# A change to a kernel

A Trainium2 kernel in raw Bass. Each change is traced through the code before it is run; then its result is given, and at the end why.

## The inputs

From the reference program:

~~~python
kernel_name = 'mk_recurrent_d1_jaxref_r8_69c168'
~~~

The reference program's inputs, by name, type and shape:

~~~text
L0_attn_x: float32 [8, 256, 128]
L0_attn_Wq: float32 [128, 128]
L0_attn_Wk: float32 [128, 128]
L0_attn_Wv: float32 [128, 128]
L0_attn_Wp: float32 [128, 128]
L0_attn_bp: float32 [128]
L0_attn_conv_w: float32 [128, 3]
L0_attn_conv_b: float32 [128]
L0_ffn_Wqkv: float32 [6, 128, 3072]
L0_ffn_q_scale: float32 [6, 64]
L0_ffn_k_scale: float32 [6, 64]
L0_ffn_Wo: float32 [6, 1024, 128]
L0_ffn_ln_g: float32 [6, 128]
L0_ffn_ln_b: float32 [6, 128]
L0_ffn_W1: float32 [6, 128, 682]
L0_ffn_b1: float32 [6, 682]
L0_ffn_W2: float32 [6, 341, 128]
L0_ffn_b2: float32 [6, 128]
~~~

## The kernel

This version passes the check below. Parts that the changes do not touch are left out, as marked.

~~~python
from contextlib import ExitStack
import numpy as np
import concourse.bass as bass
from concourse import mybir
F32 = mybir.dt.float32
F32R = mybir.dt.float32r
BF16 = mybir.dt.bfloat16
ALU = mybir.AluOpType
ACT = mybir.ActivationFunctionType
AX = mybir.AxisListType.X
P = 128
BATCHES, TOKENS, DIM = 8, 256, 128
DEPTH, HEADS, HEAD, WINDOW = 6, 16, 64, 32
INNER = HEADS * HEAD
FF = DIM * 4 * 2 // 3
QK_SCALE = 8.0
ALL = BATCHES * TOKENS
TILES = TOKENS // P
OCTET = 8 * HEAD
PAIRS = OCTET // P
CHUNKS = INNER // P
UNITS = 4
STEPS = DEPTH * BATCHES
LAG = 3
SLICES = 8
SLICE = 3 * INNER // SLICES
FF_ROWS = [min(P, FF - P * i) for i in range((FF + P - 1) // P)]
FF_N = len(FF_ROWS)
MASKED = -1.0e30
SHIFTED = TOKENS + 1
PADDED = TOKENS + 2
NORMS = 16 + TILES
SQ_SCALE = 2.0 ** 16
LN_EPS = 1e-5
LINEAR_HEAD = DIM // HEADS
TWO = 2 * TOKENS
TWOS = BATCHES // 2
TWO_TILES = TWO // P
STATE = DIM + HEADS
def build(nc, x, wq, wk, wv, wp, bp, conv_w, conv_b, wqkv, q_scale, k_scale, wo, ln_g, ln_b, w1, b1, w2,
          rotary, masks, eye, head_block, out):
    with ExitStack() as ctx:
        def sb(name, shape, dt=F32):
            return ctx.enter_context(nc.sbuf_tensor(name, shape, dt))
        def bank(name):
            return ctx.enter_context(nc.psum_tensor(name, [P, 512], F32))
        def sem(name):
            return ctx.enter_context(nc.semaphore(name))
# ... lines 49 to 102 left out
        mask_f = qk[:, 0].rearrange("p a b -> p (a b)")
        squared = squares[:].rearrange("p a b -> p (a b)")
        q_feat, k_feat = qk_rot[:, 0], qk_rot[:, 1]
        q_exp, k_exp = q_t[:, 0], q_t[:, 1]
# ... lines 107 to 114 left out
        w1_early = [staged[l % 2][:, 2 * FF * (l // 2):2 * FF * (l // 2 + 1)] for l in range(DEPTH)]
        ps_q, ps_k, ps_v, ps_qs, ps_tk, ps_po, ps_a, ps_f = (
            bank(n) for n in ("ps_q", "ps_k", "ps_v", "ps_qs", "ps_tk", "ps_po", "ps_a", "ps_f"))
        x_loaded = [sem(f"x_loaded_{p}") for p in range(TWOS)]
        eye_loaded, linear_loaded, table_loaded, mask_loaded = (
# ... lines 120 to 136 left out
        x_ready, xs_rounded, xs_ready = sem("x_ready"), sem("xs_rounded"), sem("xs_ready")
        q_done, k_done, v_done = sem("q_done"), sem("k_done"), sem("v_done")
        tq_done, tk_done, pt_done, s_done, o_done = sem("tq_done"), sem("tk_done"), sem("pt_done"), sem("s_done"), sem("o_done")
        wo_half_done, wo_done, mean_done, var_done, ff1_done, ff2_done = sem("wo_half_done"), sem("wo_done"), sem("mean_done"), sem("var_done"), sem("ff1_done"), sem("ff2_done")
        rstd_done = sem("rstd_done")
        q_squared, k_squared, v_copied, q_turned, k_turned, p_turned, exp_done, attn_copied = (
            sem(n) for n in ("q_squared", "k_squared", "v_copied", "q_turned", "k_turned", "p_turned", "exp_done", "attn_copied"))
        ssq_logged, rn_started, ln_squared, ff1_copied, gelu_done, silu_exp = (
            sem(n) for n in ("ssq_logged", "rn_started", "ln_squared", "ff1_copied", "gelu_done", "silu_exp"))
        q_scaled, k_scaled, ssq_done, ssq_clamped, rn_step, rnorm_done = (
            sem(n) for n in ("q_scaled", "k_scaled", "ssq_done", "ssq_clamped", "rn_step", "rnorm_done"))
        max_done, sub_done, sum_done, inv_done = sem("max_done"), sem("sub_done"), sem("sum_done"), sem("inv_done")
        mid_done, centered, var_ready, xn_ready, ff_mixed, final, final_step = (
            sem(n) for n in ("mid_done", "centered", "var_ready", "xn_ready", "ff_mixed", "final", "final_step"))
        q_added, k_added, q_normed, k_normed, p_normed = (
            sem(n) for n in ("q_added", "k_added", "q_normed", "k_normed", "p_normed"))
        def live(u):
            return not isinstance(u, int) or 0 <= u < UNITS * STEPS
        def live_batch(m):
            return not isinstance(m, int) or 0 <= m < STEPS
        def normed(n, j):
            return live(UNITS * n + j) or (j == 1 and live_batch(n - 2))
        def norms_before(n, j):
            u = UNITS * n + j
            return u if live(u) else UNITS * STEPS + n - STEPS
        def wait(eng, s, value):
            if not isinstance(value, int) or value > 0:
                eng.wait_ge(s, value)
        def columns(m):
            if isinstance(m, int):
                return slice(m % BATCHES * TOKENS, m % BATCHES * TOKENS + TOKENS)
            return bass.ds(m % BATCHES * TOKENS, TOKENS)
        def two(p):
            return slice(TWO * p, TWO * p + TWO)
        def by_tile(t):
            return t.rearrange("p (t c) -> p t c", c=P)
        def batch_of(m):
            return m % BATCHES if isinstance(m, int) else bass.ds(m % BATCHES, 1)
        def state(m, rows=slice(0, P), cols=slice(0, SHIFTED)):
            if isinstance(m, int):
                return x_run[rows, m % BATCHES, cols]
            return x_run[rows, bass.ds(m % BATCHES, 1), cols].rearrange("p a b -> p (a b)")
        def middle(m, cols=slice(0, SHIFTED)):
            if isinstance(m, int):
                return x_mid[:, m % 2, cols]
            return x_mid[:, bass.ds(m % 2, 1), cols].rearrange("p a b -> p (a b)")
        def span(start, size):
            return slice(start, start + size) if isinstance(start, int) else bass.ds(start, size)
        def iterations(eng, body, last_layer_differs=False):
            for n in range(LAG):
                body(n)
            if last_layer_differs:
                with eng.Fori(LAG, (DEPTH - 1) * BATCHES) as n:
                    body(n)
                with eng.Fori((DEPTH - 1) * BATCHES, STEPS - 1) as n:
                    body(n, True)
                body(STEPS - 1)
            else:
                with eng.Fori(LAG, STEPS) as n:
                    body(n)
            for n in range(STEPS, STEPS + LAG):
                body(n)
        silu_e = squares[:].rearrange("p a b -> p (a b)")
        def silu_at(n, j):
            if not isinstance(n, int) or n < STEPS:
                return []
            slot = UNITS * (n - STEPS) + j
            if 1 <= slot < BATCHES:
                return [slot - 1]
            return [BATCHES - 1] if slot == UNITS * (LAG - 1) + 2 else []
        block = ctx.enter_context(nc.Block())
        @block.sync
        def _(sp):
# ... lines 210 to 224 left out
            def layer_of(t, l):
                return t[l] if isinstance(l, int) else t[bass.ds(l, 1)].rearrange("a p c -> (a p) c")
            def load_wo(l, h):
                wait(sp, (wo_half_done, wo_done)[h], BATCHES * l)
                cols = slice(h * CHUNKS // 2 * DIM, (h + 1) * CHUNKS // 2 * DIM)
                sp.dma_start(wo_sb[:].rearrange("p c d -> p (c d)")[:, cols],
                             (wo[l] if isinstance(l, int) else layer_of(wo, l))[:, cols]).then_inc(wo_loaded[h], 16)
            def load_w1(l):
                wait(sp, ff1_done, FF_N * BATCHES * l)
                sp.dma_start(w1_sb[:], layer_of(w1, l)).then_inc(w1_loaded, 16)
            def load_w2(l):
                wait(sp, ff2_done, BATCHES * l)
                sp.dma_start(w2_sb[:].rearrange("p c d -> p (c d)"), layer_of(w2, l)).then_inc(w2_loaded, 16)
            def shift_v(n, j):
                wait(sp, v_copied, UNITS * n + j + 1)
                sp.dma_start(v_back[WINDOW:P, j, :], v_own[0:P - WINDOW, j, :]).then_inc(v_shifted[j], 16)
                if j % 2:
                    sp.dma_start(v_back[0:WINDOW, j, :], v_own[P - WINDOW:P, j - 1, :]).then_inc(v_shifted[j], 16)
# ... lines 243 to 255 left out
            def body(n, b=3, l=0, slices=True):
                if slices:
                    load_slice(n + SLICES)
                for j in range(UNITS):
                    shift_v(n, j)
                    if b == 0 and j >= 2:
                        load_wo(l, j - 2)
                    if b == 2 and j == 0:
                        load_w1(l)
                    if b == 2 and j == 2:
                        load_w2(l)
# ... lines 267 to 287 left out
        def _(pool):
# ... lines 289 to 306 left out
            def passed():
                nc.gpsimd.sem_inc(pool_passed, 1)
            def split_slice(k):
                raw = w_raw[:, span(k % 2 * SLICE, SLICE)]
                to = span(k % (2 * SLICES) * SLICE, SLICE)
                pool.wait_ge(raw_loaded, k * 16 + 16)
                passed()
                nc.gpsimd.tensor_copy(w_hi[:, to], raw).then_inc(w_rounded, 1)
                pool.wait_ge(w_rounded, k + 1)
                passed()
                nc.gpsimd.tensor_tensor(w_lo[:, to], raw, w_hi[:, to].bitcast(F32), ALU.subtract).then_inc(w_split, 1)
            for k in range(SLICES):
                split_slice(k)
            def heads(t):
                return t.rearrange("p (h d) -> p h d", d=HEAD)
            def add_halves(u, s):
                for i, scaled, added in ((0, q_scaled, q_added), (1, k_scaled, k_added)):
                    pool.wait_ge(scaled, u + 1)
                    nc.gpsimd.tensor_tensor(qk[:, s, i, :], qk[:, s, i, :], qk_rot[:, s, i, :],
                                            ALU.add).then_inc(added, 1)
            def normalise(u, s):
                pool.wait_ge(rnorm_done, u + 1)
                for i, added, normed in ((0, q_added, q_normed), (1, k_added, k_normed)):
                    pool.wait_ge(added, u + 1)
                    nc.gpsimd.tensor_tensor(heads(qk[:, s, i, :]), heads(qk[:, s, i, :]),
                                            rnorm[:, s, 8 * i:8 * i + 8].unsqueeze(2).to_broadcast([P, 8, HEAD]),
                                            ALU.mult).then_inc(normed, 1)
            def divide(u, s):
                pool.wait_ge(inv_done, u + 1)
                nc.gpsimd.tensor_tensor(heads(prob[:, s, :]), heads(prob[:, s, :]),
                                        row_inv[:, s, :].unsqueeze(2).to_broadcast([P, 8, HEAD]),
                                        ALU.mult).then_inc(p_normed, 1)
            def ff_gate(m):
                pool.wait_ge(gelu_done, m + 1)
                wait(pool, ff2_done, m)
                nc.gpsimd.tensor_tensor(ff_m[:, 0:FF_N - 1, 1:SHIFTED], ff_a[:, 0:FF_N - 1, :], ff_g[:, 0:FF_N - 1, :], ALU.mult)
                rows = slice(0, FF_ROWS[-1])
                nc.gpsimd.tensor_tensor(ff_m[rows, FF_N - 1, 1:SHIFTED], ff_a[rows, FF_N - 1, :], ff_g[rows, FF_N - 1, :],
                                        ALU.mult).then_inc(ff_mixed, 1)
            def round_x(n):
                pool.wait_ge(x_ready, n + 1)
                wait(pool, v_done, UNITS * n)
                passed()
                nc.gpsimd.tensor_copy(xs_hi[:], state(n, cols=slice(0, TOKENS))).then_inc(xs_rounded, 1)
# ... lines 351 to 354 left out
            def clear_edges():
                pool.wait_ge(bias_done, 1)
                nc.gpsimd.memset(v_back[0:WINDOW, 0:UNITS:2, :], 0.0)
                nc.gpsimd.memset(attn_t[:, :, 0:PADDED:SHIFTED], 0.0)
            def body(n, last_layer=False):
                split = n < (DEPTH - 1) * BATCHES if isinstance(n, int) else not last_layer
                for j in range(UNITS):
                    u = UNITS * n + j
                    if live(u - 3):
                        divide(u - 3, (j - 3) % 2)
                    if live(u):
                        add_halves(u, j % 2)
                    if isinstance(n, int) and u == 0:
                        clear_edges()
                    if j == 1 and live_batch(n - 3):
                        ff_gate(n - 3)
                    if j == 2 and split:
                        wait(pool, v_done, UNITS * n)
                        split_slice(n + SLICES)
                    if j == 3 and live(UNITS * (n + 1)):
                        round_x(n + 1)
                    if live(u):
                        normalise(u, j % 2)
            round_x(0)
            iterations(pool, body, last_layer_differs=True)
        @block.tensor
        def _(pe):
            def mm(o, lhs, rhs, start, stop, **kw):
                return nc.tensor.matmul(o, lhs, rhs, start=start, stop=stop, **kw)
            pe.wait_ge(memset_done, 1)
            norm_bank = (ps_qs, ps_tk, ps_po, ps_a)
            def pre_mean_of(p):
                pe.wait_ge(x_loaded[p], 16)
                mm(norm_bank[p][:], mean_w[:], x_in[:, two(p)], True, True).then_inc(pre_mean, 1)
            def pre_var_of(p):
                pe.wait_ge(pre_squared, p + 1)
                for t in range(TWO_TILES):
                    at = TWO_TILES * p + t
                    last = mm(ps_f[:, at:at + 1], squared[:, P * at:P * at + P], mean_w[:, 0:1], True, True)
                last.then_inc(pre_var, 1)
            def pre_spread_of(p):
                if p == 0:
                    pe.wait_ge(eye_loaded, 16)
                    pe.wait_ge(pre_rstd, 1)
                for t in range(TWO_TILES):
                    at = TWO_TILES * p + t
                    last = mm(norm_bank[p][:, P * t:P * t + P], rnorm[:, 0, at:at + 1].to_broadcast([P, P]), ident[:], True, True)
                last.then_inc(pre_spread, 1)
# ... lines 403 to 411 left out
            def linear_q(p):
                if p == 0:
                    pe.wait_ge(linear_loaded, 16 * 8)
                pe.wait_ge(pre_normed, p + 1)
                wait(pe, lin_q_feat, p)
                mm(ps_q[:], wqt, s_out[:, two(p)], True, True).then_inc(lin_q, 1)
            def linear_kv(p, ps, w, kept, done):
                wait(pe, kept, p)
                for t in range(TWO_TILES):
                    at = TWO * p + P * t
                    last = mm(ps[:, P * t:P * t + P], s_out[:, at:at + P], w, True, True)
                last.then_inc(done, 1)
            def linear_read(p):
                pe.wait_ge(lin_masked, p + 1)
# ... lines 426 to 433 left out
            def linear_turn(p):
                pe.wait_ge(lin_divided, p + 1)
                wait(pe, lin_mixed, p)
                for t in range(TWO_TILES):
                    last = nc.tensor.transpose(ps_tk[:, P * t:P * t + P], read[:, P * t:P * t + P], ident[:])
                last.then_inc(lin_turned, 1)
            def linear_project(p):
                if p == 0:
                    pe.wait_ge(pre_normed, TWOS - 1)
                pe.wait_ge(lin_mixed, p + 1)
                wait(pe, lin_stored, p)
                mm(ps_po[:], wpt, mixed, True, True).then_inc(lin_out, 1)
            for p in range(TWOS):
                pre_mean_of(p)
            for p in range(TWOS):
                pre_var_of(p)
            for p in range(TWOS):
                pre_spread_of(p)
            for p in range(TWOS + 1):
                if p > 0:
                    linear_state(p - 1)
                if p < TWOS:
                    linear_q(p)
                    linear_kv(p, ps_k, wkt, lin_k_feat, lin_k)
                if p > 0:
                    linear_read(p - 1)
                if p < TWOS:
                    linear_kv(p, ps_v, wvt, lin_v_kept, lin_v)
                if p > 0:
                    linear_turn(p - 1)
                    linear_project(p - 1)
            pe.wait_ge(consts_ready, 1)
            def turn_qk(u, i, s):
                ps, normed, read, done = ((ps_qs, q_normed, sub_done, tq_done), (ps_tk, k_normed, k_turned, tk_done))[i]
                wait(pe, read, u)
                pe.wait_ge(normed, u + 1)
                for c in range(PAIRS):
                    last = nc.tensor.transpose(ps[:, P * c:P * c + P], qk[:, s, i, P * c:P * c + P], ident[:])
                last.then_inc(done, 1)
            def turn_p(u, s):
                wait(pe, attn_copied, u)
                pe.wait_ge(p_normed, u + 1)
                for c in range(PAIRS):
                    last = nc.tensor.transpose(ps_po[:, P * c:P * c + P], prob[:, s, P * c:P * c + P], ident[:])
                last.then_inc(pt_done, 1)
            def project(n, j, i, ps, free, done):
                u = UNITS * n + j
                octet, tile = j // 2, j % 2
                if j == 0 and i == 0:
                    pe.wait_ge(xs_ready, n + 1)
                    pe.wait_ge(w_split, n // BATCHES * SLICES + SLICES)
                wait(pe, free, u)
                toks = slice(P * tile, P * tile + P)
                cols = span(n // BATCHES % 2 * (3 * INNER) + i * INNER + octet * OCTET, OCTET)
                mm(ps[:], xs_hi[:, toks], w_hi[:, cols], True, False)
                mm(ps[:], xs_hi[:, toks], w_lo[:, cols], False, False)
                mm(ps[:], xs_lo[:, toks], w_hi[:, cols], False, True).then_inc(done, 1)
            def scores(u, j, s):
                octet, tile = j // 2, j % 2
                pe.wait_ge(q_turned, u + 1)
                pe.wait_ge(k_turned, u + 1)
                mm(ps_qs[:], ident_b[:], mask_b[:, tile, :], True, True)
                for c in range(PAIRS):
                    for half in range(2):
                        g = 2 * c + half
                        for odd in range(2):
                            w = 2 * half + odd
                            for head in range(2):
                                rows = slice(64 * head, 64 * head + 64)
                                at = 64 * odd + WINDOW * head
                                last = mm(ps_qs[at:at + WINDOW, 64 * g:64 * g + 64],
                                          q_t[rows, s, P * c + WINDOW * w:P * c + WINDOW * w + WINDOW],
                                          k_t[rows, octet, c, WINDOW * (4 * tile + w):WINDOW * (4 * tile + w) + 64],
                                          False, True, skip_group_check=True)
                last.then_inc(s_done, 1)
            def values(u, n, j, s):
                pe.wait_ge(p_turned, u + 1)
                pe.wait_ge(v_shifted[j], (n + 1) * (32 if j % 2 else 16))
                for c in range(PAIRS):
                    for odd in range(2):
                        for head in range(2):
                            v = v_own if odd else v_back
                            o = ps_po[64 * head:64 * head + 64, P * c:P * c + P].rearrange(
                                "p (h o q) -> p h o q", h=2, o=2)[:, :, odd, :]
# ... lines 518 to 533 left out
            def ln_mean(m):
                pe.wait_ge(mid_done, m + 1)
                mm(ps_a[:, 0:TOKENS], mean_w[:], middle(m, slice(0, TOKENS)), True, True).then_inc(mean_done, 1)
            def ln_variance(m):
                pe.wait_ge(ln_squared, m + 1)
                pe.wait_ge(centered, m + 1)
                for t in range(TILES):
                    last = mm(ps_a[:, t:t + 1], lnt[:, 0, P * t:P * t + P], mean_w[:, 0:1], True, True)
                last.then_inc(var_done, 1)
            def ln_spread(n, m):
                pe.wait_ge(rnorm_done, norms_before(n, 1) + 1)
                wait(pe, ff1_copied, FF_N * m)
                for t in range(TILES):
                    last = mm(ps_f[:, P * t:P * t + P], rnorm[:, 1, 16 + t:17 + t].to_broadcast([P, P]), ident[:], True, True)
                last.then_inc(rstd_done, 1)
            def bias_fold():
                pe.wait_ge(bias_loaded, 16 * (DEPTH + 3))
                for l in range(DEPTH):
                    for half in range(2):
                        for i, rows in enumerate(FF_ROWS):
                            at = FF_N * (2 * l + half) + i
                            last = mm(ps_a[0:rows, at:at + 1], w1_early[l][:, FF * half + P * i:FF * half + P * i + rows],
                                      lnb_sb[:, l:l + 1], True, True)
                last.then_inc(bias_done, 1)
            def ff_up(m, i):
                rows = FF_ROWS[i]
                if i == 0:
                    wait(pe, x_ready, BATCHES + m)
                    pe.wait_ge(xn_ready, m + 1)
                    pe.wait_ge(w1_loaded, m // BATCHES * 16 + 16)
                else:
                    pe.wait_ge(ff1_copied, FF_N * m + i)
                mm(ps_f[0:rows, 0:TOKENS], w1_sb[:, P * i:P * i + rows], xn[:], True, True)
                mm(ps_f[0:rows, TOKENS:2 * TOKENS], w1_sb[:, FF + P * i:FF + P * i + rows], xn[:], True, True
                   ).then_inc(ff1_done, 1)
            def ff_down(m):
                if live_batch(m + 1):
                    pe.wait_ge(xn_ready, m + 2)
                else:
                    pe.wait_ge(ff1_copied, FF_N * (m + 1))
                pe.wait_ge(ff_mixed, m + 1)
                pe.wait_ge(w2_loaded, m // BATCHES * 16 + 16)
                for i, rows in enumerate(FF_ROWS):
                    rows += i == FF_N - 1
                    for late in range(2):
                        to = slice(64 * late, 64 * late + 64)
                        last = mm(ps_f[to, 0:SHIFTED], w2_sb[0:rows, i, to], ff_m[0:rows, i, 1 - late:1 - late + SHIFTED],
                                  i == 0, i == FF_N - 1, skip_group_check=True)
                last.then_inc(ff2_done, 1)
            def body(n):
                for j in range(UNITS):
                    u = UNITS * n + j
                    for i, ps, free, done in ((0, ps_q, q_squared, q_done), (1, ps_k, k_squared, k_done)):
                        if live(u):
                            project(n, j, i, ps, free, done)
                        if live(u - 2):
                            turn_qk(u - 2, i, j % 2)
                        if i == 1 and j == 0 and live_batch(n - 2):
                            ln_mean(n - 2)
                        if i == 0 and j == 1 and live_batch(n - 2):
                            ln_variance(n - 2)
                        if i == 0 and j == 2 and live_batch(n - 2):
                            ln_spread(n, n - 2)
                        if i == 0 and j == 3 and live_batch(n - 2):
                            ff_up(n - 2, 1)
                    if isinstance(n, int) and u == 0:
                        bias_fold()
                    if live(u):
                        project(n, j, 2, ps_v, v_copied, v_done)
                    if j == 2 and live_batch(n - 3):
                        ff_down(n - 3)
                    if live(u - 3):
                        turn_p(u - 3, (j - 3) % 2)
                    if live(u - 2):
                        scores(u - 2, (j - 2) % UNITS, j % 2)
                    if j == 1 and live_batch(n - 1):
                        out_projection(n - 1, 0)
                    if j == 0 and live_batch(n - 3):
                        ff_up(n - 3, 2)
                    if j == 2 and live_batch(n - 2):
                        ff_up(n - 2, 0)
                    if j == 3 and live_batch(n - 1):
                        out_projection(n - 1, 1)
                    if live(u - 3):
                        values(u - 3, n if j >= 3 else n - 1, (j - 3) % UNITS, (j - 3) % 2)
            iterations(pe, body)
        @block.scalar
        def _(act):
            nc.scalar.preload_act_table_set("natural_log_exp_and_others")
            for dst, src in ((wqt, wq), (wkt, wk), (wvt, wv), (block_sb, head_block), (conv_sb, conv_w), (convb_sb, conv_b),
                             (wpt, wp), (bp_sb, bp)):
                act.dma_start(dst, src).then_inc(linear_loaded, 16)
            def pre_square(p):
                act.wait_ge(pre_centered, p + 1)
                nc.scalar.activation(squared[:, two(p)], s_out[:, two(p)], ACT.Square).then_inc(pre_squared, 1)
            def pre_start():
                act.wait_ge(pre_stepped, 1)
                nc.scalar.activation(ssq_ln[:, 0, 0:16], ssq_c[:, 0, 0:16], ACT.Ln).then_inc(pre_logged, 1)
                act.wait_ge(pre_logged, 1)
                nc.scalar.activation(rn_0[:, 0, 0:16], ssq_ln[:, 0, 0:16], ACT.Exp, scale=-0.5).then_inc(pre_started, 1)
            def linear_exp(p, ps, turned, e, negative, exped, feat):
                act.wait_ge(turned, p + 1)
                wait(act, feat, p)
                nc.scalar.activation(e, ps[:], ACT.Relu, scale=-1.0).then_inc(negative, 1)
                act.wait_ge(negative, p + 1)
                nc.scalar.activation(e, e, ACT.Exp, scale=-1.0).then_inc(exped, 1)
            def linear_keep_v(p):
                act.wait_ge(lin_v, p + 1)
                wait(act, lin_state, p - 1)
                nc.scalar.copy(v_feat[:, p % 2, :, 0:P], by_tile(ps_v[:])).then_inc(lin_v_kept, 1)
            def linear_centre(p):
                act.wait_ge(linear_loaded, 16 * 8)
                act.wait_ge(pre_normed, p + 1)
                wait(act, lin_mixed, p)
                nc.scalar.activation(local, s_out[:, two(p)], ACT.Identity, bias=convb_sb, scale=conv_sb[:, 1:2]
                                     ).then_inc(lin_centre, 1)
            def keep_state(p):
                act.wait_ge(pre_normed, p + 1)
                for late in range(2):
                    rows = slice(64 * late, 64 * late + 64)
                    last = nc.scalar.copy(x_run[rows, 2 * p:2 * p + 2, late:late + TOKENS],
                                          s_out[rows, two(p)].rearrange("p (b t) -> p b t", b=2))
                last.then_inc(x_ready, 2)
            def linear_store(p):
                act.wait_ge(lin_out, p + 1)
                act.wait_ge(lin_conv, 2 * p + 2)
                nc.scalar.activation(s_out[:, two(p)], ps_po[:], ACT.Identity, bias=bp_sb).then_inc(lin_stored, 1)
            for p in range(TWOS):
                pre_square(p)
            pre_start()
            for p in range(TWOS + 1):
                if p > 0:
                    linear_centre(p - 1)
                if p < TWOS:
                    linear_exp(p, ps_q, lin_q, q_exp, lin_q_neg, lin_q_exp, lin_q_feat)
                    linear_exp(p, ps_k, lin_k, k_exp, lin_k_neg, lin_k_exp, lin_k_feat)
                    linear_keep_v(p)
                    keep_state(p)
                if p > 0:
                    linear_store(p - 1)
            def copy(o, i):
                return nc.scalar.copy(o, i)
            def squares_of(u, i, s):
                wait(act, ssq_done, 2 * (u - 2) + i + 1)
                act.wait_ge((q_scaled, k_scaled)[i], u + 1)
                nc.scalar.activation(squares[:, s, OCTET * i:OCTET * i + OCTET], (ps_q, ps_k)[i][:], ACT.Square
                                     ).then_inc((q_squared, k_squared)[i], 1)
            def keep_v(u, n, j):
                wait(act, o_done, u - 3)
                if j % 2 == 0:
                    wait(act, v_shifted[j + 1], 32 * n)
                act.wait_ge(v_done, u + 1)
                copy(v_own[:, j, :], ps_v[:]).then_inc(v_copied, 1)
            def keep_turned(u, j, s):
                octet, tile = j // 2, j % 2
                wait(act, s_done, u - 1)
                act.wait_ge(tq_done, u + 1)
                copy(q_t[:, s, :], ps_qs[:]).then_inc(q_turned, 1)
                act.wait_ge(tk_done, u + 1)
                copy(k_t[:, octet, :, WINDOW + P * tile:WINDOW + P * tile + P],
                     ps_tk[:].rearrange("p (c t) -> p c t", t=P)).then_inc(k_turned, 1)
            def keep_p(u, s):
                wait(act, o_done, u - 1)
                act.wait_ge(pt_done, u + 1)
                for h in range(2):
                    rows = slice(64 * h, 64 * h + 64)
                    last = copy(p_bd[rows, s, :, h, :], ps_po[rows, :].rearrange("p (g q) -> p g q", q=WINDOW))
                last.then_inc(p_turned, 1)
            def start_norms(n, j):
                c, s = norms_before(n, j), j % 2
                act.wait_ge(ssq_clamped, c + 1)
                nc.scalar.activation(ssq_ln[:, s, :], ssq_c[:, s, :], ACT.Ln).then_inc(ssq_logged, 1)
                act.wait_ge(ssq_logged, c + 1)
                nc.scalar.activation(rn_0[:, s, :], ssq_ln[:, s, :], ACT.Exp, scale=-0.5).then_inc(rn_started, 1)
            def keep_attention(u, m, j):
                octet, tile = j // 2, j % 2
                wait(act, (wo_half_done, wo_done)[octet], m)
                act.wait_ge(o_done, u + 1)
                copy(attn_t[:, PAIRS * octet:PAIRS * octet + PAIRS, 1 + P * tile:1 + P * tile + P],
                     ps_po[:].rearrange("p (c t) -> p c t", t=P)).then_inc(attn_copied, 1)
            def ln_square(m):
                act.wait_ge(centered, m + 1)
                nc.scalar.activation(lnt[:, 0, :], xc[:], ACT.Square).then_inc(ln_squared, 1)
            def ff_copy(m, i):
                rows = FF_ROWS[i]
                act.wait_ge(ff1_done, FF_N * m + i + 1)
                if i == 0:
                    wait(act, ff_mixed, m)
                    act.wait_ge(bias_ready, 1)
                at = m // BATCHES * (2 * FF_N) + i
                nc.scalar.activation(ff_a[0:rows, i, :], ps_f[0:rows, 0:TOKENS], ACT.Identity,
                                     bias=b1_sb[0:rows, span(at, 1)])
                nc.scalar.activation(ff_g[0:rows, i, :], ps_f[0:rows, TOKENS:2 * TOKENS], ACT.Identity,
                                     bias=b1_sb[0:rows, span(at + FF_N, 1)]).then_inc(ff1_copied, 1)
            def gelu(m):
                act.wait_ge(ff1_copied, FF_N * (m + 1))
                nc.scalar.activation(ff_g[:].rearrange("p a b -> p (a b)"),
                                     ff_g[:].rearrange("p a b -> p (a b)"), ACT.Gelu).then_inc(gelu_done, 1)
            def silu_start(b):
                act.wait_ge(x_ready, STEPS + b + 1)
                for late in range(2):
                    rows = slice(64 * late, 64 * late + 64)
                    last = nc.scalar.activation(silu_e[rows, columns(b)], state(b, rows, slice(late, late + TOKENS)),
                                                ACT.Exp, scale=-1.0)
                last.then_inc(silu_exp, 1)
            def body(n):
                for j in range(UNITS):
                    u = UNITS * n + j
                    if live(u - 2):
                        keep_turned(u - 2, (j - 2) % UNITS, j % 2)
                    if live(u):
                        squares_of(u, 0, j % 2)
                    if j == 0 and live(u - 3):
                        keep_p(u - 3, (j - 3) % 2)
                    if live(u):
                        squares_of(u, 1, j % 2)
                    if j > 0 and live(u - 3):
                        keep_p(u - 3, (j - 3) % 2)
                    if j == 0 and live_batch(n - 2):
                        ln_square(n - 2)
                    if j == 1 and live_batch(n - 3):
                        nc.scalar.preload_act_table_set("natural_log_exp_and_others")
                    if normed(n, j):
                        start_norms(n, j)
                    if j == 0 and live_batch(n - 3):
                        ff_copy(n - 3, 2)
                    if j >= 2 and live_batch(n - 2):
                        ff_copy(n - 2, j - 2)
                    if live(u - 2):
                        act.wait_ge(sub_done, u - 1)
                        nc.scalar.activation(prob[:, j % 2, :], prob[:, j % 2, :], ACT.Exp,
                                             scale=QK_SCALE).then_inc(exp_done, 1)
                    if live(u):
                        keep_v(u, n, j)
                    if live(u - 3):
                        keep_attention(u - 3, n if j >= 3 else n - 1, (j - 3) % UNITS)
                    if j == 0 and live_batch(n - 3):
                        gelu(n - 3)
                    for b in silu_at(n, j):
                        silu_start(b)
            iterations(act, body)
        @block.vector
        def _(dve):
            V = nc.vector
            V.memset(mean_w[:], 1.0 / P)
            V.memset(v_feat[:, :, :, P:STATE], 1.0)
            V.memset(x_run[64:P, :, 0:1], 0.0)
            V.memset(x_run[0:64, :, TOKENS:SHIFTED], 0.0)
            V.memset(ssq[:], 1.0).then_inc(memset_done, 1)
            def pre_center(p):
                dve.wait_ge(pre_mean, p + 1)
                V.tensor_tensor(s_out[:, two(p)], x_in[:, two(p)], (ps_qs, ps_tk, ps_po, ps_a)[p][:], ALU.subtract
                                ).then_inc(pre_centered, 1)
            def pre_refine():
                var, r0, a, b = (t[:, 0, 0:16] for t in (ssq_c, rn_0, rn_a, rn_b))
                dve.wait_ge(pre_var, TWOS)
                V.tensor_scalar(var, ps_f[:, 0:16], LN_EPS, None, ALU.add).then_inc(pre_stepped, 1)
                dve.wait_ge(pre_started, 1)
                V.scalar_tensor_tensor(out=a, in0=var, scalar=-0.5, in1=r0, op0=ALU.mult, op1=ALU.mult).then_inc(pre_stepped, 1)
                dve.wait_ge(pre_stepped, 2)
                V.tensor_tensor(b, a, r0, ALU.mult).then_inc(pre_stepped, 1)
                dve.wait_ge(pre_stepped, 3)
                V.scalar_tensor_tensor(out=rnorm[:, 0, 0:16], in0=b, scalar=1.5, in1=r0, op0=ALU.add, op1=ALU.mult
                                       ).then_inc(pre_rstd, 1)
            def pre_normalise(p):
                dve.wait_ge(pre_spread, p + 1)
                dve.wait_ge(pre_centered, p + 1)
                V.tensor_tensor(s_out[:, two(p)], s_out[:, two(p)], (ps_qs, ps_tk, ps_po, ps_a)[p][:], ALU.mult
                                ).then_inc(pre_normed, 1)
            def batches(t, cols):
                return t.rearrange("p (b t) -> p b t", b=2)[:, :, cols]
# ... lines 805 to 812 left out
            def linear_mask(p):
                dve.wait_ge(lin_state, p + 1)
                wait(dve, lin_read, p)
                V.tensor_tensor(masked, ps_f[:].rearrange("p (b c) -> p b c", b=2)[:, :, 0:STATE],
                                block_sb.unsqueeze(1).to_broadcast([P, 2, STATE]), ALU.mult).then_inc(lin_masked, 1)
            def linear_feature(p, ps, e, exped, feat, used, done):
                dve.wait_ge(exped, p + 1)
                wait(dve, used, p - 1)
                V.scalar_tensor_tensor(out=feat[:, p % 2], in0=ps[:], scalar=0.0, in1=e, op0=ALU.max, op1=ALU.add
                                       ).then_inc(done, 1)
            def linear_divide(p):
                dve.wait_ge(lin_read, p + 1)
                V.tensor_scalar(den, ps_f[:, TWO - HEADS * TWO_TILES:TWO], 1e-6, None, ALU.max).then_inc(lin_den, 1)
                dve.wait_ge(lin_den, 2 * p + 1)
                V.reciprocal(den_inv, den).then_inc(lin_den, 1)
# ... lines 828 to 832 left out
            def linear_mix(p):
                dve.wait_ge(lin_turned, p + 1)
                dve.wait_ge(lin_conv, 2 * p + 2)
                wait(dve, lin_out, p)
                V.tensor_tensor(mixed, ps_tk[:], local, ALU.add).then_inc(lin_mixed, 1)
            for p in range(TWOS):
                pre_center(p)
            pre_refine()
            for p in range(TWOS):
                pre_normalise(p)
            dve.wait_ge(linear_loaded, 16 * 8)
            for p in range(TWOS + 1):
                if p > 0:
                    linear_conv(p - 1)
                    linear_mask(p - 1)
                if p < TWOS:
                    linear_feature(p, ps_q, q_exp, lin_q_exp, q_feat, lin_read, lin_q_feat)
                if p > 0:
                    linear_divide(p - 1)
                if p < TWOS:
                    linear_feature(p, ps_k, k_exp, lin_k_exp, k_feat, lin_state, lin_k_feat)
                if p > 0:
                    linear_mix(p - 1)
            dve.wait_ge(eye_loaded, 16)
            dve.wait_ge(mask_loaded, 16)
            V.tensor_copy(ident_b[:], ident[:])
            V.tensor_copy(mask_b[:].rearrange("p a b -> p (a b)"), mask_f).then_inc(consts_ready, 1)
            def heads(t):
                return t.rearrange("p (h d) -> p h d", d=HEAD)
            def halves(t):
                return t.rearrange("p (h a c) -> p h a c", a=2, c=HEAD // 2)
            def rotate(n, j, i):
                u = UNITS * n + j
                s = j % 2
                tile = j % 2
                ps, done, scaled, added = ((ps_q, q_done, q_scaled, q_added), (ps_k, k_done, k_scaled, k_added))[i]
                wait(dve, (tq_done, tk_done)[i], u - 1)
                wait(dve, added, u - 1)
                dve.wait_ge(done, u + 1)
                at = n // BATCHES * (4 * TILES * HEAD) + (2 * i * TILES + tile) * HEAD
                cos = table[:, span(at, HEAD)]
                sin = table[:, span(at + TILES * HEAD, HEAD)]
                V.tensor_tensor(heads(qk[:, s, i, :]), heads(ps[:]),
                                cos.unsqueeze(1).to_broadcast([P, 8, HEAD]), ALU.mult)
                V.tensor_tensor(halves(qk_rot[:, s, i, :]), halves(ps[:])[:, :, ::-1, :],
                                sin.rearrange("p (a c) -> p a c", a=2).unsqueeze(1).to_broadcast([P, 8, 2, HEAD // 2]),
                                ALU.mult).then_inc(scaled, 1)
            def sum_squares(u, i, s):
                dve.wait_ge((q_squared, k_squared)[i], u + 1)
                V.tensor_reduce(ssq[:, s, 8 * i:8 * i + 8], heads(squares[:, s, OCTET * i:OCTET * i + OCTET]), AX,
                                ALU.add).then_inc(ssq_done, 1)
            def clamp(n, j):
                u, s = UNITS * n + j, j % 2
                if live(u):
                    dve.wait_ge(ssq_done, 2 * u + 2)
                if j == 1 and live_batch(n - 2):
                    dve.wait_ge(var_ready, n - 1)
                V.tensor_scalar(ssq_c[:, s, :], ssq[:, s, :], 1e-24, SQ_SCALE, ALU.max, ALU.mult).then_inc(ssq_clamped, 1)
            def newton_1(n, j):
                s = j % 2
                dve.wait_ge(rn_started, norms_before(n, j) + 1)
                V.scalar_tensor_tensor(out=rn_a[:, s, :], in0=ssq_c[:, s, :], scalar=-0.5, in1=rn_0[:, s, :],
                                       op0=ALU.mult, op1=ALU.mult).then_inc(rn_step, 1)
            def newton_2(n, j):
                s = j % 2
                dve.wait_ge(rn_step, 2 * norms_before(n, j) + 1)
                V.tensor_tensor(rn_b[:, s, :], rn_a[:, s, :], rn_0[:, s, :], ALU.mult).then_inc(rn_step, 1)
            def newton_3(n, j):
                u, s = UNITS * n + j, j % 2
                dve.wait_ge(rn_step, 2 * norms_before(n, j) + 2)
                wait(dve, k_normed, u - 1 if live(u) else UNITS * STEPS)
                V.scalar_tensor_tensor(out=rnorm[:, s, :], in0=rn_b[:, s, :], scalar=1.5, in1=rn_0[:, s, :],
                                       op0=ALU.add, op1=ALU.mult).then_inc(rnorm_done, 1)
            def find_max(u, s):
                dve.wait_ge(s_done, u + 1)
                V.tensor_reduce(row_max[:, s, :], heads(ps_qs[:]), AX, ALU.max).then_inc(max_done, 1)
            def less_max(u, s):
                dve.wait_ge(max_done, u + 1)
                wait(dve, pt_done, u - 1)
                V.tensor_tensor(heads(prob[:, s, :]), heads(ps_qs[:]),
                                row_max[:, s, :].unsqueeze(2).to_broadcast([P, 8, HEAD]),
                                ALU.subtract).then_inc(sub_done, 1)
            def sums(u, s):
                dve.wait_ge(exp_done, u + 1)
                V.tensor_reduce(row_sum[:, s, :], heads(prob[:, s, :]), AX, ALU.add).then_inc(sum_done, 1)
                dve.wait_ge(sum_done, u + 1)
                wait(dve, p_normed, u - 1)
                V.reciprocal(row_inv[:, s, :], row_sum[:, s, :]).then_inc(inv_done, 1)
            def after_attention(m):
                dve.wait_ge(wo_done, m + 1)
                V.tensor_tensor(middle(m), state(m), ps_a[:, 0:SHIFTED], ALU.add).then_inc(mid_done, 1)
            def ln_center(m):
                dve.wait_ge(mean_done, m + 1)
                dve.wait_ge(mid_done, m + 1)
                V.tensor_tensor(xc[:], middle(m, slice(0, TOKENS)), ps_a[:, 0:TOKENS], ALU.subtract).then_inc(centered, 1)
            def ln_var(m):
                dve.wait_ge(var_done, m + 1)
                V.tensor_scalar(ssq[:, 1, 16:NORMS], ps_a[:, 0:TILES], LN_EPS, 1.0 / SQ_SCALE, ALU.add, ALU.mult
                                ).then_inc(var_ready, 1)
            def ln_normalise(m):
                dve.wait_ge(rstd_done, m + 1)
                dve.wait_ge(centered, m + 1)
                wait(dve, ff1_done, FF_N * m)
                V.scalar_tensor_tensor(out=xn[:], in0=ps_f[:, 0:TOKENS], scalar=g_sb[:, span(m // BATCHES, 1)], in1=xc[:],
                                       op0=ALU.mult, op1=ALU.mult).then_inc(xn_ready, 1)
            def after_ff(m):
                dve.wait_ge(ff2_done, m + 1)
                dve.wait_ge(mid_done, m + 1)
                V.tensor_tensor(state(m), middle(m), ps_f[:, 0:SHIFTED], ALU.add).then_inc(x_ready, 1)
            def bias_add():
                dve.wait_ge(bias_done, 1)
                sums = ps_a[:, 0:DEPTH * 2 * FF_N].rearrange("p (a i) -> p a i", i=FF_N)
                given, folded = (t[:].rearrange("p (a i) -> p a i", i=FF_N) for t in (b1_all, b1_sb))
                V.tensor_tensor(folded[:, :, 0:FF_N - 1], given[:, :, 0:FF_N - 1], sums[:, :, 0:FF_N - 1], ALU.add)
                rows = slice(0, FF_ROWS[-1])
                V.tensor_tensor(folded[rows, :, FF_N - 1:FF_N], given[rows, :, FF_N - 1:FF_N], sums[rows, :, FF_N - 1:FF_N],
                                ALU.add).then_inc(bias_ready, 1)
            def silu(b):
                c = columns(b)
                e = silu_e[:, c]
                dve.wait_ge(silu_exp, b + 1)
                V.tensor_scalar(e, e, 1.0, None, ALU.add).then_inc(final_step, 1)
                dve.wait_ge(final_step, 4 * b + 1)
                V.reciprocal(e, e).then_inc(final_step, 1)
                dve.wait_ge(final_step, 4 * b + 2)
                for late in range(2):
                    rows = slice(64 * late, 64 * late + 64)
                    last = V.tensor_tensor(e[rows, :], e[rows, :], state(b, rows, slice(late, late + TOKENS)), ALU.mult)
                last.then_inc(final_step, 1)
                dve.wait_ge(final_step, 4 * b + 3)
                V.tensor_tensor(e, e, s_out[:, c], ALU.mult).then_inc(final_step, 1)
                dve.wait_ge(final_step, 4 * b + 4)
                V.tensor_tensor(s_out[:, c], e, x_in[:, c], ALU.add).then_inc(final, 1)
            def body(n):
                for j in range(UNITS):
                    u = UNITS * n + j
                    if live(u):
                        rotate(n, j, 0)
                    if j == 2 and live_batch(n - 2):
                        ln_normalise(n - 2)
                    if live(u):
                        rotate(n, j, 1)
                    if j == 0 and live_batch(n - 2):
                        ln_center(n - 2)
                    if j == 1 and live_batch(n - 2):
                        ln_var(n - 2)
                    if live(u):
                        sum_squares(u, 0, j % 2)
                        sum_squares(u, 1, j % 2)
                    if normed(n, j):
                        clamp(n, j)
                    if j == 2 and live_batch(n - 3):
                        after_ff(n - 3)
                    if live(u - 2):
                        find_max(u - 2, j % 2)
                    if normed(n, j):
                        newton_1(n, j)
                    if j == 3 and normed(n, j):
                        newton_2(n, j)
                        newton_3(n, j)
                    if j == 3 and live_batch(n - 1):
                        after_attention(n - 1)
                    if live(u - 2):
                        less_max(u - 2, j % 2)
                    if j != 3 and normed(n, j):
                        newton_2(n, j)
                        newton_3(n, j)
                    if live(u - 2):
                        sums(u - 2, j % 2)
                    if isinstance(n, int) and n == 0 and j == 0:
                        bias_add()
                    for b in silu_at(n, j):
                        silu(b)
            dve.wait_ge(zeros_ready, 1)
            dve.wait_ge(table_ready, 1)
            iterations(dve, body)
def rotary_tables():
    f = np.float32
    half = np.arange(0, HEAD, 2, dtype=f)
    inv_freq = f(1.0) / np.power(f(10000.0), half / f(HEAD))
    t = np.arange(TOKENS, dtype=f)
    freqs = t[:, None] * inv_freq[None, :]
    base = (half + f(0.4 * HEAD)) / f(1.4 * HEAD)
    power = (t - f(TOKENS // 2)) / f(WINDOW // 2)
    scale = np.power(base[None, :], power[:, None])
    cos, sin = np.cos(freqs), np.sin(freqs)
    both = []
    for sc in (scale, f(1.0) / scale):
        both.append(np.concatenate([cos * sc, cos * sc], -1))
        both.append(np.concatenate([-sin * sc, sin * sc], -1))
    tab = np.stack(both) * f(SQ_SCALE ** 0.5)
    return np.ascontiguousarray(tab.reshape(4, TILES, P, HEAD).transpose(2, 0, 1, 3).reshape(P, -1).astype(f))
def score_masks():
    q = np.arange(WINDOW)[:, None]
    k = np.arange(WINDOW)[None, :]
    seen = np.concatenate([k >= q, k <= q], 1)
    m = np.where(seen, 0.0, MASKED)[None, None, :, None, None, None, :]
    m = np.broadcast_to(m, (2, 2, WINDOW, TILES, PAIRS, 2, 2 * WINDOW)).copy()
    m[0, :, :, 0, :, 0, 0:WINDOW] = MASKED
    return m.reshape(P, TILES * 512).astype(np.float32)
def kernel(**inputs):
# ... lines 1034 to 1036 left out
    def turned(w):
        return np.ascontiguousarray(w.T)
# ... lines 1039 to 1060 left out
    aps = [nc.dram_tensor("in_" + k, v.shape, mybir.dt.from_np(v.dtype), kind="ExternalInput").ap()
           for k, v in arrays.items()]
    out = nc.dram_tensor("out", (P, ALL), F32, kind="ExternalOutput").ap()
# ... lines 1064 to 1068 left out
~~~

## The check

Each version is built for the chip and then run in the instruction-level simulator with its race detector on. The run must end, and the outputs must be finite and agree with the reference within bounds. A version can fail by a data race, a semaphore race, a deadlock, NaN or inf, wrong values, a read of memory that it has not written, or a refusal by the build. The simulator fills memory that was never written with NaN and refuses most reads of bytes that still belong to an earlier tile.

## Change 1, to the kernel above

~~~diff
--- before.py
+++ after.py
@@ -583,7 +583,7 @@
             def body(n):
                 for j in range(UNITS):
                     u = UNITS * n + j
-                    for i, ps, free, done in ((0, ps_q, q_squared, q_done), (1, ps_k, k_squared, k_done)):
+                    for i, ps, free, done in ((0, ps_q, q_scaled, q_done), (1, ps_k, k_scaled, k_done)):
                         if live(u):
                             project(n, j, i, ps, free, done)
                         if live(u - 2):
@@ -675,7 +675,7 @@
                 return nc.scalar.copy(o, i)
             def squares_of(u, i, s):
                 wait(act, ssq_done, 2 * (u - 2) + i + 1)
-                act.wait_ge((q_scaled, k_scaled)[i], u + 1)
+                act.wait_ge((q_done, k_done)[i], u + 1)
                 nc.scalar.activation(squares[:, s, OCTET * i:OCTET * i + OCTET], (ps_q, ps_k)[i][:], ACT.Square
                                      ).then_inc((q_squared, k_squared)[i], 1)
             def keep_v(u, n, j):
@@ -684,11 +684,13 @@
                     wait(act, v_shifted[j + 1], 32 * n)
                 act.wait_ge(v_done, u + 1)
                 copy(v_own[:, j, :], ps_v[:]).then_inc(v_copied, 1)
-            def keep_turned(u, j, s):
-                octet, tile = j // 2, j % 2
+            def keep_turned_q(u, s):
                 wait(act, s_done, u - 1)
                 act.wait_ge(tq_done, u + 1)
                 copy(q_t[:, s, :], ps_qs[:]).then_inc(q_turned, 1)
+            def keep_turned_k(u, j):
+                octet, tile = j // 2, j % 2
+                wait(act, s_done, u - 1)
                 act.wait_ge(tk_done, u + 1)
                 copy(k_t[:, octet, :, WINDOW + P * tile:WINDOW + P * tile + P],
                      ps_tk[:].rearrange("p (c t) -> p c t", t=P)).then_inc(k_turned, 1)
@@ -739,15 +741,17 @@
             def body(n):
                 for j in range(UNITS):
                     u = UNITS * n + j
-                    if live(u - 2):
-                        keep_turned(u - 2, (j - 2) % UNITS, j % 2)
                     if live(u):
                         squares_of(u, 0, j % 2)
-                    if j == 0 and live(u - 3):
-                        keep_p(u - 3, (j - 3) % 2)
+                    if live(u - 2):
+                        keep_turned_q(u - 2, j % 2)
+                    if j == 1 and live_batch(n - 3):
+                        gelu(n - 3)
                     if live(u):
                         squares_of(u, 1, j % 2)
-                    if j > 0 and live(u - 3):
+                    if live(u - 2):
+                        keep_turned_k(u - 2, (j - 2) % UNITS)
+                    if live(u - 3):
                         keep_p(u - 3, (j - 3) % 2)
                     if j == 0 and live_batch(n - 2):
                         ln_square(n - 2)
@@ -763,12 +767,12 @@
                         act.wait_ge(sub_done, u - 1)
                         nc.scalar.activation(prob[:, j % 2, :], prob[:, j % 2, :], ACT.Exp,
                                              scale=QK_SCALE).then_inc(exp_done, 1)
+                    if j == 0 and live_batch(n - 3):
+                        nc.scalar.preload_act_table_set("gelu_and_others")
                     if live(u):
                         keep_v(u, n, j)
                     if live(u - 3):
                         keep_attention(u - 3, n if j >= 3 else n - 1, (j - 3) % UNITS)
-                    if j == 0 and live_batch(n - 3):
-                        gelu(n - 3)
                     for b in silu_at(n, j):
                         silu_start(b)
             iterations(act, body)
@@ -865,10 +869,10 @@
                 u = UNITS * n + j
                 s = j % 2
                 tile = j % 2
-                ps, done, scaled, added = ((ps_q, q_done, q_scaled, q_added), (ps_k, k_done, k_scaled, k_added))[i]
+                ps, squared, scaled, added = ((ps_q, q_squared, q_scaled, q_added), (ps_k, k_squared, k_scaled, k_added))[i]
                 wait(dve, (tq_done, tk_done)[i], u - 1)
                 wait(dve, added, u - 1)
-                dve.wait_ge(done, u + 1)
+                dve.wait_ge(squared, u + 1)
                 at = n // BATCHES * (4 * TILES * HEAD) + (2 * i * TILES + tile) * HEAD
                 cos = table[:, span(at, HEAD)]
                 sin = table[:, span(at + TILES * HEAD, HEAD)]
@@ -968,6 +972,7 @@
                     u = UNITS * n + j
                     if live(u):
                         rotate(n, j, 0)
+                        sum_squares(u, 0, j % 2)
                     if j == 2 and live_batch(n - 2):
                         ln_normalise(n - 2)
                     if live(u):
@@ -977,7 +982,6 @@
                     if j == 1 and live_batch(n - 2):
                         ln_var(n - 2)
                     if live(u):
-                        sum_squares(u, 0, j % 2)
                         sum_squares(u, 1, j % 2)
                     if normed(n, j):
                         clamp(n, j)
@@ -985,18 +989,13 @@
                         after_ff(n - 3)
                     if live(u - 2):
                         find_max(u - 2, j % 2)
+                        less_max(u - 2, j % 2)
                     if normed(n, j):
                         newton_1(n, j)
-                    if j == 3 and normed(n, j):
                         newton_2(n, j)
                         newton_3(n, j)
                     if j == 3 and live_batch(n - 1):
                         after_attention(n - 1)
-                    if live(u - 2):
-                        less_max(u - 2, j % 2)
-                    if j != 3 and normed(n, j):
-                        newton_2(n, j)
-                        newton_3(n, j)
                     if live(u - 2):
                         sums(u - 2, j % 2)
                     if isinstance(n, int) and n == 0 and j == 0:
~~~

### Trace

1. Inventory in diff order.
   - PE `body`: the `free` semaphore of `project` for ps_q/ps_k becomes q_scaled/k_scaled.
   - `squares_of`: waits q_done/k_done.
   - `keep_turned` splits into `keep_turned_q` (ps_qs to q_t) and `keep_turned_k` (ps_tk to k_t).
   - ACT `body`: squares q, turned q, gelu at j==1, squares k, turned k, keep_p for every j. A preload of "gelu_and_others" is added at j==0, and gelu leaves the end of j==0.
   - `rotate`: waits q_squared/k_squared.
   - DVE `body`: `sum_squares(u, 0)` moves behind the q rotation. `less_max` moves directly behind `find_max`, and the three newton steps become contiguous for every j.

2. Does ps_q still have exclusive use? The chain for unit u is: PE increments q_done to u+1; ACT waits `(q_done, k_done)[i], u + 1`, reads with Square, and increments q_squared to u+1; DVE waits `dve.wait_ge(squared, u + 1)`, reads twice, and increments q_scaled on the second read; PE `wait(pe, free, u)` for unit u+1 needs q_scaled >= u+1. For u=0 the PE wait is skipped. For u=1 it needs 1, which both reads precede. For u=191 it needs 191. ACT and DVE never read the bank together, and q_scaled transitively covers the Square. The PSUM page calls even two simultaneous readers of one bank x quadrant a collision, and `squared` closes that.

3. Are squares and their sums ordered? The write to slot s waits ssq_done >= 2(u-2)+i+1. Increments still alternate q(u)=2u+1, k(u)=2u+2, because `sum_squares(u, 0)` comes before `sum_squares(u, 1)` with no other source between. u=2, i=0 waits 1, the q sum of unit 0; i=1 waits 2. `clamp` waits 2u+2, after both. The earlier ssq write at slot s could meet the read by clamp(u-2), but newton_1(u-2) waited rn_started, which follows ssq_clamped. Closed.

4. The first Square used to sit behind rotate(0), hence behind the DVE preamble, zeros_ready and table_ready. Is it now too early? q_done=1 comes from PE after `pe.wait_ge(consts_ready, 1)`, and DVE posts that at its preamble's end. PE's own `pre_var` reads of `squared` precede it, and the TensorE page has matmuls finishing in program order. zeros_ready no longer covers `squares`, but ACT's later writes (keep_v, keep_p) follow `start_norms`, whose ssq_clamped wait comes from DVE after those two waits. Allocation lines are left out. The printed alias on `squares` is squared/silu_e. bias_fold's staged buffers were read with no order against the old Square either, and `clear_edges` points to v_back and attn_t.

5. silu_e shares squares. silu_start(0) runs at n=48, j=1. At n=48, j=0 ACT waits sub_done for unit 190, posted by DVE after iteration 47's sums, so both slots are drained.

6. The split copies. q_t: `wait(act, s_done, u - 1)` and tq_done; k_t has its own s_done wait and tk_done. ps_qs is rewritten by `scores` after q_turned, and ps_tk by the next `turn_qk` after k_turned. Both protections remain.

7. Deadlock over a middle unit u.
   - PE: project q needs q_scaled u; turn q(u-2) needs sub_done u-2 and q_normed u-1; project k needs k_scaled u; turn k needs k_turned u-2. All come from earlier steps.
   - ACT: squares q needs project q. keep_turned_q needs turn q, which PE issues before project k. Squares k needs project k. keep_turned_k needs turn k.
   - DVE: rotate q needs q_squared and tq_done u-1; rotate k needs k_squared, which ACT reaches without any current DVE result.
   - PE turn_p(u-3) needs v_copied u through project v, and p_normed from sums(u-3), one step back. keep_p(u-3) then runs, and start_norms(u) needs only clamp(u).
   No cycle there.

8. Does newton after less_max close one, notably at j==3? `find_max` needs scores(u-2), which needs q_turned/k_turned u-1, both ahead of start_norms on ACT. `less_max` adds pt_done u-3, turn_p(u-4), already issued. Neither needs rnorm of unit u. newton_3 waits k_normed u-1, a Pool normalise of the last step. sums needs exp_done, behind start_norms on ACT, which clamp has released.

9. Layer-norm detours. j=0: ln_center needs ln_mean (after turn k); ln_square follows keep_p, which needs only turn_p. j=1: ln_var needs ln_variance, which needs ln_square at j=0; clamp needs var_ready. j=2: ln_normalise follows rotate q and needs ln_spread, which needs rnorm_done of j=1; PE issues it before project k. after_ff needs ff_down, which needs xn_ready and ff_mixed. out_projection's waits are left out; its matmuls are issued after scores, and the moved DVE ops do not come ahead of ln_var or after_attention in a way that the printed lines contradict.

10. Gelu moved. ff_copy(n-3,2) at j=0 precedes it; gelu waits ff1_copied 3(m+1). Pool's `ff_gate` at j=1 waits gelu_done m+1, after add_halves(u), while ACT's gelu waits on nothing from Pool at this step. ff_g is next written at j=2, and `ff_copy` i==0 waits ff_mixed m, so ff_gate(n-3) is done. The last one is n=50, j=1, m=47; ff_down(47) is at j=2 and silu slot 10 follows.

11. Table sets. The ScalarE page lists "gelu_and_others", so the name is known. After that preload come copies, then Square at j=1, as they followed Gelu before. gelu precedes the natural-log preload at j==1, and start_norms' Ln follows that. At n=49, j=0 silu_start(3) runs Exp after the gelu preload; previously it ran after Gelu itself. The ScalarE page says the back end places a load before every activation that needs one.

12. less_max writes prob slot s after pt_done u-3 and reads row_max after max_done. ACT Exp waits sub_done. rn_0, rn_a and rn_b keep their waits, and rn_step counts stay 2c+1, 2c+2 because increments keep their order. In the tail, n=48 and 49 at j=1, norms_before gives 192 and 193, and newton_3 waits k_normed 192, which is reachable.

13. Weighing: the riskiest new access is ACT's Square on ps_q directly after the matmul, with PE reuse gated by q_scaled only. `dve.wait_ge(squared, u + 1)` inside rotate closes it. No ring of waits and no uncovered buffer came out, and arithmetic is unchanged. The remaining doubt lies in the unseen out_projection waits and the preload. The forecast is a pass.

Verdict before the run: it passes the check (chance of passing: 88 in 100).

### Result

The version passed the check.

## Why change 1 passed

A near version failed with a data race:

~~~text
PsumBankConflict: PSUM bank conflict (core 0): Activation READ(ps_q) and the earlier DVE READ(ps_q) both use PSUM bank 0, partitions 0-31, and nothing orders them: the earlier instruction is DVE instruction #57 and engine Activation is only synchronized with DVE instructions through #55.
Prior Instruction I-3781 : DVE TensorTensor out=[dt.float32@qk_rot_set:[[2048, 128], [1, 512]]] in=[dt.float32@ps_q_set+32:[[512, 128], [64, 8], [-32, 2], [1, 32]], dt.float32@table_set+128:[[3072, 128], [0, 8], [1, 64]]] op=AluOpType.mult  update:S[q_scaled]++1
[cut]
~~~

From that version to this one (the hunks that bear on the fault; 7 others are left out):

~~~diff
--- before.py
+++ after.py
@@ -873,8 +870,8 @@
                 s = j % 2
                 tile = j % 2
-                ps, done, scaled, added = ((ps_q, q_done, q_scaled, q_added), (ps_k, k_done, k_scaled, k_added))[i]
+                ps, squared, scaled, added = ((ps_q, q_squared, q_scaled, q_added), (ps_k, k_squared, k_scaled, k_added))[i]
                 wait(dve, (tq_done, tk_done)[i], u - 1)
                 wait(dve, added, u - 1)
-                dve.wait_ge(done, u + 1)
+                dve.wait_ge(squared, u + 1)
                 at = n // BATCHES * (4 * TILES * HEAD) + (2 * i * TILES + tile) * HEAD
                 cos = table[:, span(at, HEAD)]
~~~

The weak place is bank ps_q (ps_k likewise), now read by ACT as soon as `(q_done, k_done)[i], u + 1` is met. Before the change ACT waited q_scaled, so it read after both DVE products. With that order gone, `dve.wait_ge(squared, u + 1)` in `rotate` supplies the reverse one: matmul, Square, two DVE products, q_scaled, next matmul. The PE's single wait on q_scaled then covers the Square too, since q_scaled for a unit is posted only after q_squared.

In the near version `rotate` waited `done`, the same matmul semaphore as the Square. Its message names Activation READ(ps_q) against the DVE TensorTensor that reads ps_q with a [-32, 2] step and updates q_scaled: the second product of `rotate`. The hunk for its PE wait is not printed; whatever that wait was, it guards the bank's rewrite and orders nothing between the two readers.

The deciding rule is in the message and in the Trainium skill's PSUM page: two engines on one bank and 32-partition quadrant at once collide, reads against reads included. The near version was not run on a chip here; the page measures ScalarE-read with VectorE-read raising the error there.

The trace in hindsight. The forecast was right. Step 2 decided it, with the q_done, q_squared, q_scaled chain. Step 4's remark that "bias_fold's staged buffers were read with no order against the old Square either" matters only if the two share bytes: bias_fold reads `w1_early`, a view of `staged`, and whether that shares bytes with `squares` is left out. Step 8 is false in "a Pool normalise of the last step": `k_normed` reaches u-1 with `normalise` of unit u-2, two steps back, so the wait is easier to meet than the step says and its conclusion stands. Step 4's other aliases also rest on left-out allocations. Step 9 rests partly on the left-out out_projection, and step 11 on the page's account of table loads. The pass settles, for the simulator, the deadlock doubts of steps 7 to 9 and the build's acceptance of the added preload; table contents on a chip were not run.

To carry over. When a change lets two engines read one PSUM bank after the same matmul, look for a wait that orders the two readers, besides the wait that guards the bank's next write.
